# A change to a kernel

A Trainium2 kernel in raw Bass. Each change is traced through the code before it is run; then its result is given, and at the end why.

## The inputs

From the reference program:

~~~python
kernel_name = 'mk_dlrm_tower_d1_rec_r8_ae8b43'
~~~

The reference program's inputs, by name, type and shape:

~~~text
dense_ctx: float32 [512, 16]
ids: int32 [512, 39]
tbl_0: float32 [12500, 16]
tbl_1: float32 [12500, 16]
tbl_2: float32 [1000, 16]
tbl_3: float32 [1250, 16]
tbl_4: float32 [1250, 16]
tbl_5: float32 [1000, 16]
tbl_6: float32 [1250, 16]
tbl_7: float32 [125000, 16]
tbl_8: float32 [125000, 16]
tbl_9: float32 [1000, 16]
tbl_10: float32 [125000, 16]
tbl_11: float32 [125000, 16]
tbl_12: float32 [1250, 16]
tbl_13: float32 [125000, 16]
tbl_14: float32 [1250, 16]
tbl_15: float32 [1000, 16]
tbl_16: float32 [1250, 16]
tbl_17: float32 [12500, 16]
tbl_18: float32 [1000, 16]
tbl_19: float32 [12500, 16]
tbl_20: float32 [125000, 16]
tbl_21: float32 [1250, 16]
tbl_22: float32 [1250, 16]
tbl_23: float32 [12500, 16]
tbl_24: float32 [1000, 16]
tbl_25: float32 [1000, 16]
tbl_26: float32 [12500, 16]
tbl_27: float32 [1250, 16]
tbl_28: float32 [12500, 16]
tbl_29: float32 [125000, 16]
tbl_30: float32 [125000, 16]
tbl_31: float32 [12500, 16]
tbl_32: float32 [125000, 16]
tbl_33: float32 [125000, 16]
tbl_34: float32 [1250, 16]
tbl_35: float32 [12500, 16]
tbl_36: float32 [12500, 16]
tbl_37: float32 [1250, 16]
tbl_38: float32 [1000, 16]
W_top1: float32 [400, 512]
b_top1: float32 [512]
W_top2: float32 [512, 256]
b_top2: float32 [256]
W_top3: float32 [256, 1]
L0_rec_W0: float32 [128, 1521]
L0_rec_b0: float32 [128]
L0_rec_W1: float32 [128, 4992]
L0_rec_b1: float32 [128]
L0_rec_W2: float32 [128, 4992]
L0_rec_b2: float32 [128]
~~~

## The kernel

This version passes the check below. Parts that the changes do not touch are left out, as marked.

~~~python
from contextlib import ExitStack
import numpy as np
import concourse.bass as bass
from concourse import mybir
F32 = mybir.dt.float32
F32R = mybir.dt.float32r
I32 = mybir.dt.int32
ALU = mybir.AluOpType
ACT = mybir.ActivationFunctionType
AX_X = mybir.AxisListType.X
VOCABS = [12500, 12500, 1000, 1250, 1250, 1000, 1250, 125000, 125000, 1000, 125000, 125000, 1250,
          125000, 1250, 1000, 1250, 12500, 1000, 12500, 125000, 1250, 1250, 12500, 1000, 1000, 12500,
          1250, 12500, 125000, 125000, 12500, 125000, 125000, 1250, 12500, 12500, 1250, 1000]
B, FIELDS, D, H = 512, 39, 16, 128
CTX = 16
N1, N2 = 512, 256
COLS = B * D
CW = 512
CHUNKS = COLS // CW
CB = CW // D
HALF_CHUNKS = CHUNKS // 2
# ... lines 22 to 27 stand in the diff
QT = -(-SHIFTS // SPT)
QT_LAST = (SPT - 1) * FIELDS
X_ROWS = FIELDS + SPT * QT - 1
DUP = X_ROWS - FIELDS
XC = X_ROWS * CW
GF = 512 // H
GROUPS = -(-FIELDS // GF)
D_GROUPS = (1, 4, 6, 9)
A_GROUPS = (0, 2, 3, 5, 7, 8)
ND, NA = len(D_GROUPS), len(A_GROUPS)
D_RING, A_RING = 2, 3
# ... lines 39 to 41 left out
PARTS = [(0, HALF_CHUNKS), (HALF_CHUNKS, CHUNKS - 4), (CHUNKS - 4, CHUNKS)]
PART_AT = {HALF_CHUNKS: 0, CHUNKS - 1: 1}
FPG = 128 // CB
GATHERS = -(-FIELDS // FPG)
HALF_G = GATHERS // 2
LAST_G = CB * (FIELDS - FPG * (GATHERS - 1))
FPG0 = 128 // BLK_B
GATHERS0 = -(-FIELDS // FPG0)
X_ROWS0 = FIELDS + FPG0 * (GATHERS0 - 1)
# ... lines 51 to 64 stand in the diff
LATE_HIGH_X1_AT, LATE_LOW_X1_AT = (3, 2), (3, 2)
PRODUCTS_AT = {(0, 3): (0,), (1, 0): (1,), (1, 2): (2,), (1, 3): (3,), (2, 0): (4, 5), (2, 2): (6,)}
LATE_PRODUCTS_AT = {(1, 0): (0,), (1, 2): (1, 2), (1, 3): (3,), (2, 0): (4,), (2, 2): (5,), (2, 3): (6,)}
FIRST_TILES = 4
ROWS_AT, LATE_ROWS_AT = (0, 5), (1, 0)
LATE = (1,)
# ... lines 71 to 77 stand in the diff
FIRST_DIAG_AT = {(0, 1): 1, (1, 1): 2, (1, 3): 3}
FIRST_PRODUCTS_AT = {(0, 2): 2, (0, 3): 3}
SECOND_PRODUCTS_AT = {(2, 2): (0,), (2, 3): (1, 2), (3, 0): (3, 4), (3, 1): (5, 6)}
WARM_UP = 8
GATHER_AT = ((0, 1), (0, 3), (1, 1), (1, 2), (1, 3), (2, 1), (2, 3), (3, 1), (3, 2), (3, 3))
FIRST_GATHER_AT = 3 * ((0, 3),) + 3 * ((1, 3),) + 4 * ((2, 3),) + ((3, 0), (3, 1), (3, 2)) + 2 * ((3, 3),)
W2_LOADS = HALF_CHUNKS - 1
# ... lines 85 to 93 left out
def is_late(n):
    return isinstance(n, int) and n in LATE
def is_zero(count):
    return isinstance(count, int) and count == 0
# ... lines 98 to 100 left out
def build(nc, picks0, picks, tables, x_first, x_rows, w0a, w0b, w1, w2, biases, b1_row, ctx_in, wt1, wt1c, bt1, wt2, bt2, wt3,
          ident_in, mask_in, out):
    with ExitStack() as stack:
        def sb(name, shape, dt=F32):
            return stack.enter_context(nc.sbuf_tensor(name, shape, dt))
# ... lines 106 to 109 left out
        picks0_sb, picks_sb = sb("picks0_sb", [128, PICKS0], I32), sb("picks_sb", [128, PICKS], I32)
        ids0_sb = picks0_sb[:, 0:BLKS * GATHERS0].rearrange("p (i g) -> p i g", g=GATHERS0)
        bases0_sb, bases_sb = picks0_sb[:, BLKS * GATHERS0:PICKS0], picks_sb[:, CHUNKS * GATHERS:PICKS]
        ids_sb = picks_sb[:, 0:CHUNKS * GATHERS].rearrange("p (a g) -> p a g", g=GATHERS)
        rows0 = sb("rows0", [128, BLKS, GATHERS0], I32)
        rows_now = sb("rows_now", [128, 2, GATHERS], I32)
        passed = sb("passed", [128, 1], I32)
        emb0 = sb("emb0", [128, BLKS, GATHERS0, D])
        emb = sb("emb", [128, BUFS, GATHERS, D])
        w0_sb = sb("w0_sb", [PK, QT, H])
        w1_hi = sb("w1_hi", [128, FIELDS, H], F32R)
        w1_lo = sb("w1_lo", [128, FIELDS, H], F32R)
        w2_sb = sb("w2_sb", [128, FIELDS, H])
        bias_sb = sb("bias_sb", [128, 3])
        bias0d = sb("bias0d", [128, 1])
        bias2d = sb("bias2d", [128, 1])
        b1_rows = sb("b1_rows", [128, H])
        no_bias = sb("no_bias", [128, H])
        bt1_sb = sb("bt1_sb", [128, N1 // 128])
# ... lines 129 to 135 stand in the diff
        x1_hi = sb("x1_hi", [128, 2, CW], F32R)
        x1_lo = sb("x1_lo", [128, 2, CW], F32R)
# ... lines 138 to 145 stand in the diff
        w0b_sb = g_sb[0:PK, 0:QT, H:2 * H]
        h1 = products[:, 0:N1 // 128, :]
        h2 = products[:, N1 // 128:N1 // 128 + N2 // 128, :]
        y_sb = products[0:1, N1 // 128 + N2 // 128, :]
        wt1_sb = shifted[:, 0:3, :]
        wt2_sb = shifted[:, 3:5, :].rearrange("p a (t n) -> p (a t) n", n=N2)
        wt1c_sb, ctx_sb = shifted[0:CTX, 5, :], shifted[0:CTX, 6, :]
        quad_ps, g_ps = ps("quad_ps"), ps("g_ps")
        xt_ps, z3_ps = quad_ps[:, 0:BLKS * FIELDS], quad_ps[:, 256:512]
        rows_ps = ps("rows_ps")
# ... lines 156 to 162 left out
        first_products, first_summed, first_diag = sem("first_products"), sem("first_summed"), sem("first_diag")
        gathered = [[sem(f"gathered_{half}{buf}") for buf in range(BUFS)] for half in ("first", "second")]
# ... lines 165 to 174 left out
        z1_summed, z1_biased = sem("z1_summed"), sem("z1_biased")
        transposed, xt_ready = sem("transposed"), sem("xt_ready")
        diag_copied = [sem("diag_copied_first"), sem("diag_copied_second")]
# ... lines 178 to 180 left out
        x2t_ready = sem("x2t_ready")
        g_ready, g_stored = sem("g_ready"), sem("g_stored")
        z3_ready, z3_stored = sem("z3_ready"), sem("z3_stored")
# ... lines 184 to 187 left out
        def buf_of(m):
            return 0 if isinstance(m, int) and m == 1 else 1
        def gathers_until(m):
            return 16 * HALF_G * (1 if isinstance(m, int) and m < 2 else m - 1)
        def stored(m):
            return m + BLKS
        @block.gpsimd
        def _(pool):
            def pick_rows(m, u):
                ids_now = ids_sb[:, bass.ds(m, 1), :].rearrange("p a g -> p (a g)")
                if not (isinstance(m, int) and m < 3):
                    pool.wait_ge(gathered[1][buf_of(m - 2)], gathers_until(m - 2))
                nc.gpsimd.tensor_tensor(rows_now[:, u, :], ids_now, bases_sb, ALU.add).then_inc(rows_picked, 1)
                pool.wait_ge(rows_picked, m)
                nc.gpsimd.tensor_tensor(passed[:, :], bases_sb[:, 0:1], bases_sb[:, 0:1], ALU.add)
            def gather(m, u, g):
                parts, half, buf = 128 if g < GATHERS - 1 else LAST_G, g // HALF_G, buf_of(m)
                if g in (0, HALF_G):
                    if not (isinstance(m, int) and m < 3):
                        pool.wait_ge(written[half], 32 * (m - 1))
                    if half == 0:
                        pick_rows(m, u)
                    elif not (isinstance(m, int) and m < 3):
                        nc.gpsimd.tensor_tensor(passed[:, :], bases_sb[:, 0:1], bases_sb[:, 0:1], ALU.add)
                nc.gpsimd.indirect_dma_start(
                    out=emb[0:parts, buf, g, :], out_offset=None, in_=tables[:, :],
                    in_offset=bass.IndirectOffsetOnAxis(ap=rows_now[0:parts, u, g:g + 1], axis=0),
                ).then_inc(gathered[half][buf], 16)
            def gather_first(i, g):
                parts = 128 if g < GATHERS0 - 1 else LAST_G0
                nc.gpsimd.indirect_dma_start(
                    out=emb0[0:parts, i, g, :], out_offset=None, in_=tables[:, :],
                    in_offset=bass.IndirectOffsetOnAxis(ap=rows0[0:parts, i, g:g + 1], axis=0),
                ).then_inc(first_gathered[i], 16)
            def add(n, i, k):
# ... lines 223 to 226 left out
                if k == ADDS - KEEP and not is_zero(q):
                    pool.wait_ge(x2t_ready, q)
                now, more = 2 + GF * (k % KEEP), 2 + GF * (KEEP + k)
                to = parts[:, i % 2, now:now + GF, :]
                if k >= ADDS - KEEP:
                    to = left[:, :, now:now + GF].rearrange("p h k -> p k h")
                nc.gpsimd.tensor_tensor(to, parts[:, i % 2, now:now + GF, :], parts[:, i % 2, more:more + GF, :],
                                        ALU.add).then_inc(pool_added, 1)
            def body(n, order=(), at=GATHER_AT):
                for i in range(BLKS):
                    for k in range(ADDS):
                        add(n, i, k)
                        for place, (m, u, g) in zip(at, order):
                            if place == (i, k):
                                gather(m, u, g)
            def ahead(n, u, last=False):
                order = [(n + 2, u, g) for g in range(HALF_G, GATHERS)]
                return order if last else order + [(n + 3, 1 - u, g) for g in range(HALF_G)]
            pool.wait_ge(ids0_loaded, 16)
            bases0 = bases0_sb.unsqueeze(1).to_broadcast([128, BLKS, GATHERS0])
            nc.gpsimd.tensor_tensor(rows0[:, :, :], ids0_sb, bases0, ALU.add).then_inc(first_picked, 1)
            pool.wait_ge(first_picked, 1)
            nc.gpsimd.tensor_tensor(passed[:, :], bases0_sb[:, 0:1], bases0_sb[:, 0:1], ALU.add)
# ... lines 250 to 257 left out
            with pool.Fori(1, CHUNKS // 2 - 2) as h:
                for u in range(2):
                    body(2 * h + u, ahead(2 * h + u, u))
            body(CHUNKS - 4, ahead(CHUNKS - 4, 0))
            body(CHUNKS - 3, ahead(CHUNKS - 3, 1, last=True))
            with pool.Fori(CHUNKS - 2, CHUNKS) as n:
                body(n)
        @block.sync
        def _(sp):
            def value(count):
                return count if isinstance(count, int) else sp.snap(sp.to_reg(count))
            def write_first(i):
                sp.wait_ge(first_gathered[i], 16 * GATHERS0)
                def write(row, g0, g1, parts):
                    dst = bass.AP(x_first.tensor, (i * X_ROWS0 + row) * 128, [[D, parts], [FPG0 * 128, g1 - g0], [1, D]])
                    sp.dma_start(dst, emb0[0:parts, i, g0:g1, :]).then_inc(first_written[i], 16)
# ... lines 274 to 276 left out
            def load_first(i):
                sp.wait_ge(first_written[i], 48)
                cols = slice(128 * i, 128 * (i + 1))
                for s in range(SPT):
                    rows = slice(FIELDS * s, FIELDS * (s + 1))
                    src = bass.AP(x_first.tensor, (i * X_ROWS0 + s * QT) * 128, [[128, FIELDS], [128, QT], [1, 128]])
                    sp.dma_start(shifted[rows, :, cols], src).then_inc(first_loaded[i], 16)
                    if i > 0:
                        src = bass.AP(x_first.tensor, i * X_ROWS0 * 128, [[128, FIELDS], [1, 128]])
                        sp.dma_start(rows3[rows, cols], src).then_inc(first_loaded[i], 16)
            def write_x(m, half):
                buf, there = buf_of(m), value(gathers_until(m))
                sp.wait_ge(gathered[half][buf], there)
                def write(row, g0, g1, parts):
                    dst = bass.AP(x_rows.tensor, m * XC + row * CW, [[D, parts], [FPG * CW, g1 - g0], [1, D]])
                    sp.dma_start(dst, emb[0:parts, buf, g0:g1, :]).then_inc(written[half], 16)
                if half == 0:
# ... lines 294 to 298 left out
            def load_x(m):
                all_written = value(32 * m)
                sp.wait_ge(written[0], all_written)
                sp.wait_ge(written[1], all_written)
                if isinstance(m, int) and m == 1:
                    sp.wait_ge(first_products, BLKS)
                    sp.wait_ge(transposed, BLKS)
                else:
                    before, multiplied = value(stored(m - 1)), value(QT * (m - 1))
                    sp.wait_ge(transposed, before)
                    sp.wait_ge(products_ready, multiplied)
                for half, (t0, t1) in enumerate(((0, FIRST_TILES), (FIRST_TILES, QT))):
                    for s in reversed(range(SPT)):
                        rows = slice(FIELDS * s, FIELDS * (s + 1))
                        src = bass.AP(x_rows.tensor, m * XC + (s * QT + t0) * CW, [[CW, FIELDS], [CW, t1 - t0], [1, CW]])
                        sp.dma_start(shifted[rows, t0:t1, :], src).then_inc(x_loaded[half], 16)
                        if half == 0 and s == SPT - 1:
                            for common in range(SPT):
                                rows = slice(FIELDS * common, FIELDS * (common + 1))
# ... lines 318 to 330 stand in the diff
            sp.dma_start(ident[:, :], ident_in).then_inc(small_loaded, 16)
            sp.dma_start(mask[:, :], mask_in).then_inc(small_loaded, 16)
            sp.dma_start(b1_rows[:, :], b1_row.to_broadcast([128, H])).then_inc(small_loaded, 16)
            for i in range(BLKS):
                write_first(i)
                load_first(i)
            write_x(1, 0)
# ... lines 338 to 342 left out
            late = ((bt1_sb[:, :], bt1), (bt2_sb[:, :], bt2), (wt3_sb[:, :], wt3))
            for dst, src in late:
                sp.dma_start(dst, src).then_inc(late_loaded, 16)
            def load_w2(j, count):
                sp.dma_start(w2_sb[:, bass.ds(j, count), :], w2[:, bass.ds(j, count), :]).then_inc(late_loaded, 16)
            def body(n, u, w2_at=None, loading=True, writing=True):
                copy_diag(n, u, 0)
                copy_diag(n, u, 1)
                if w2_at is not None:
# ... lines 352 to 359 left out
            with sp.Fori(1, HALF_CHUNKS // 2) as h:
                for u in range(2):
                    body(2 * h + u, u, ((2 * h + u) * W2_STEP - (2 * W2_STEP - W2_FIRST), W2_STEP))
            with sp.Fori(HALF_CHUNKS // 2, CHUNKS // 2 - 2) as h:
                for u in range(2):
                    body(2 * h + u, u)
            body(CHUNKS - 4, 0)
            body(CHUNKS - 3, 1, writing=False)
            body(CHUNKS - 2, 0, loading=False, writing=False)
            body(CHUNKS - 1, 1, loading=False, writing=False)
            sp.wait_ge(products_ready, QT * (CHUNKS - 1))
            for dst, src in ((wt1_sb, wt1), (wt1c_sb, wt1c), (wt2_sb, wt2), (ctx_sb, ctx_in)):
                sp.dma_start(dst, src).then_inc(mlp_loaded, 16)
            sp.wait_ge(mlp_stored, N1 // 128 + N2 // 128 + 1)
            sp.dma_start(out, y_sb[:, :]).then_inc(out_written, 16)
            sp.wait_ge(out_written, 16)
        @block.vector
        def _(dve):
            def multiply_l0(m, t):
                dve.wait_ge(rows_ready, m)
                dve.wait_ge(x_loaded[t >= FIRST_TILES], 16 * SPT * m)
                if isinstance(m, int) and m == 1:
# ... lines 382 to 384 left out
                nc.vector.tensor_tensor(products[0:PK, t, :], shifted[0:PK, t, :], rows_ps[0:PK, :], ALU.mult
                                        ).then_inc(products_ready, 1)
            def multiply_first(i):
                dve.wait_ge(first_loaded[i], 32 * SPT)
                cols = slice(128 * i, 128 * (i + 1))
                rows = rows3[:, cols].unsqueeze(1).to_broadcast([PK, QT, 128])
                nc.vector.tensor_tensor(products[0:PK, :, cols], shifted[0:PK, :, cols], rows, ALU.mult
                                        ).then_inc(first_products, 1)
            def low_first(i):
                dve.wait_ge(x1_hi_ready, i + 1)
                cols = slice(128 * i, 128 * (i + 1))
                nc.vector.scalar_tensor_tensor(x1_lo[:, 0, cols], quad_ps[:, cols], bias_sb[:, 0:1],
                                               x1_hi[:, 0, cols].bitcast(F32), ALU.add, ALU.subtract
# ... lines 398 to 405 stand in the diff
                nc.vector.scalar_tensor_tensor(x1_lo[:, u, :], quad_ps[:, :], bias_sb[:, 0:1],
                                               x1_hi[:, u, :].bitcast(F32), ALU.add, ALU.subtract
                                               ).then_inc(x1_lo_ready, 1)
            def sum_x1(n):
                nc.vector.tensor_reduce(z[:, 0, bass.ds(n * CB, CB)], quad_ps[:, :].rearrange("p (b d) -> p b d", d=D),
                                        AX_X, ALU.add).then_inc(z1_summed, 1)
            def add_group(n, u, i, d):
                q = BLKS * n + i
                dve.wait_ge(d_filled, ND * q + d + 1)
                if d == 0:
                    if is_zero(n):
                        dve.wait_ge(xt_ready, i + 1)
                    elif i == 0:
                        dve.wait_ge(xt_ready, stored(n))
                    if not (isinstance(q, int) and q < 2):
                        dve.wait_ge(x2t_ready, q - 1)
                for at, j in enumerate(fields_of(D_GROUPS[d])):
                    k = (D_ENDS[d - 1] if d else 0) + at
# ... lines 424 to 427 left out
                    if k >= NDF - 2:
                        now = left[:, :, k % 2]
                        if k == NDF - 2 and not is_zero(q):
                            dve.wait_ge(x2t_ready, q)
                    nc.vector.scalar_tensor_tensor(now, d_ps[d % D_RING][:, H * at:H * (at + 1)], xt[:, u, i, j:j + 1],
                                                   before, ALU.mult, ALU.add).then_inc(vector_added, 1)
            def reduce_parts(n, i):
                q = BLKS * n + i
# ... lines 436 to 444 stand in the diff
                        add_group(0, 0, i, d)
                        if i < BLKS - 1 and d == 1:
                            low_first(i + 1)
                        if (i, d) in FIRST_DIAG_AT:
                            diag_first(FIRST_DIAG_AT[i, d])
                        if i > 0 and d == FIRST_REDUCE_AT:
# ... lines 451 to 457 left out
            def body(n, u, last=False):
                late = is_late(n)
                low_x1_at = (PART_LOW_X1_AT if isinstance(n, int) and n in PART_AT else
                             LATE_LOW_X1_AT if late else LOW_X1_AT)
                products_at = LATE_PRODUCTS_AT if late else PRODUCTS_AT
                for i in range(BLKS):
                    for d in range(ND):
                        add_group(n, u, i, d)
                        if d == (FIRST_REDUCE_AT if i == 0 and isinstance(n, int) and n == 1 else REDUCE_AT):
# ... lines 467 to 469 left out
                        if last and (i, d) == BIAS_Z1_AT:
                            dve.wait_ge(z1_summed, CHUNKS)
                            nc.vector.tensor_scalar(z[:, 0, :], z[:, 0, :], bias0d[:, :], None, ALU.add
                                                    ).then_inc(z1_biased, 1)
                        if (i, d) == low_x1_at and not last:
                            low_x1(n + 1, 1 - u)
                        if not last:
# ... lines 477 to 485 left out
            nc.vector.tensor_scalar(bias0d[:, :], bias_sb[:, 0:1], float(D), None, ALU.mult)
            nc.vector.tensor_scalar(bias2d[:, :], bias_sb[:, 2:3], float(D), None, ALU.mult
                                    ).then_inc(bias_ready, 1)
            dve.wait_ge(w0_loaded, 32)
            nc.vector.tensor_tensor(w0_sb[:, :, :], w0_sb[:, :, :], w0b_sb, ALU.add).then_inc(w0_ready, 1)
# ... lines 491 to 505 left out
            with dve.Fori(HALF_CHUNKS // 2 + 1, CHUNKS // 2 - 1) as h:
                for u in range(2):
                    body(2 * h + u, u)
            body(CHUNKS - 2, 0)
            body(CHUNKS - 1, 1, last=True)
            reduce_parts(CHUNKS - 1, BLKS - 1)
        @block.tensor
        def _(pe):
            def layer0(m, t):
                pe.wait_ge(products_ready, QT * (m - 1) + t + 1)
                rows = PK if t < QT - 1 else QT_LAST
                nc.tensor.matmul(quad_ps[:, :], w0_sb[0:rows, t, :], products[0:rows, t, :],
                                 start=(t == 0), stop=(t == QT - 1)).then_inc(products_used, 1)
            def transpose(bank, i):
                return nc.tensor.transpose(bank[:, FIELDS * i:FIELDS * (i + 1)],
                                           rows3[0:FIELDS, 128 * i:128 * (i + 1)], ident[:, :])
            def transposes():
                for i in range(BLKS):
                    mm = transpose(xt_ps, i)
                mm.then_inc(transposed, 1)
            def layer0_first(i):
                pe.wait_ge(first_products, i + 1)
                cols = slice(128 * i, 128 * (i + 1))
                for t in range(QT):
                    rows = PK if t < QT - 1 else QT_LAST
                    mm = nc.tensor.matmul(quad_ps[:, cols], w0_sb[0:rows, t, :], products[0:rows, t, cols],
                                          start=(t == 0), stop=(t == QT - 1))
                mm.then_inc(first_summed, 1)
            def transpose_first(i):
                pe.wait_ge(first_loaded[i], 32 * SPT)
                if i in FIRST_BATCHES:
                    pe.wait_ge(first_diag, i)
                transpose(rows_ps, i).then_inc(transposed, 1)
            def layer1(n, u, i, g, transposing=False, starting=False, ending=False, g_of=None):
                q = BLKS * n + i
                fields = fields_of(g)
                if g in D_GROUPS:
                    d = D_GROUPS.index(g)
                    bank, filled = d_ps[d % D_RING], d_filled
                    if d >= D_RING:
                        pe.wait_ge(vector_added, NDF * q + D_ENDS[d - D_RING])
                    elif not is_zero(q):
                        pe.wait_ge(vector_added, NDF * (q - 1) + D_ENDS[ND - D_RING + d])
                else:
                    a = A_GROUPS.index(g)
                    bank, filled = a_ps[(NA * i + a) % A_RING], a_filled
                    if a >= A_RING or not is_zero(q):
                        pe.wait_ge(staged_ready, NA * q + a - A_RING + 1)
                def multiply(x, w, start=False, stop=False):
                    return nc.tensor.matmul(bank[:, 0:H * len(fields)], x[:, u, 128 * i:128 * (i + 1)],
                                            w[:, fields[0]:fields[-1] + 1, :].rearrange("p j h -> p (j h)"),
                                            start=start, stop=stop)
                if is_zero(q) and g in W1_PART_AT:
                    pe.wait_ge(w1_hi_ready, W1_PART_AT[g] + 1)
                multiply(x1_hi, w1_hi, start=True)
                if is_zero(q) and g in W1_PART_AT:
# ... lines 562 to 580 stand in the diff
                    pe.wait_ge(x1_lo_ready, i + 1)
# ... lines 582 to 597 stand in the diff
                    pe.wait_ge(z3_stored, part)
                for j in range(FIELDS):
                    mm = nc.tensor.matmul(z3_ps[:, 0:(c1 - c0) * CB], w2_sb[:, j, :],
                                          g_sb[:, j, c0 * CB - base:c1 * CB - base],
                                          start=(j == 0), stop=(j == FIELDS - 1))
                mm.then_inc(z3_ready, 1)
            def first_body():
                for i in range(BLKS):
                    for g in range(GROUPS):
# ... lines 607 to 613 stand in the diff
                        if (i, g) in SECOND_L0_AT:
                            layer0(1, SECOND_L0_AT[i, g])
                        for ahead in FIRST_TRANSPOSE_AT.get((i, g), ()):
                            transpose_first(ahead)
# ... lines 618 to 640 stand in the diff
                            transposes()
                        if not last and (i, g) in l0_at:
                            if part is not None and l0_at[i, g] == 0:
# ... lines 644 to 650 stand in the diff
            pe.wait_ge(small_loaded, 64)
            transpose_first(0)
            pe.wait_ge(w0_ready, 1)
            layer0_first(0)
            pe.wait_ge(diag_set, 1)
            pe.wait_ge(x1_hi_ready, 1)
            first_body()
            pe.wait_ge(x1_hi_ready, stored(1))
# ... lines 659 to 664 left out
            with pe.Fori(HALF_CHUNKS // 2 + 1, CHUNKS // 2 - 1) as h:
                for u in range(2):
                    body(2 * h + u, u)
            body(CHUNKS - 2, 0)
            body(CHUNKS - 1, 1, last=True)
            banks = [rows_ps, d_ps[0], d_ps[1], a_ps[0]]
            last_q = BLKS * CHUNKS - 1
            pe.wait_ge(mlp_loaded, 16 * 4)
            pe.wait_ge(z1_biased, 1)
            def mlp1(mt, rows):
                cols = slice(128 * mt, 128 * (mt + 1))
# ... lines 676 to 682 stand in the diff
                nc.tensor.matmul(banks[mt][:, :], wt1c_sb[:, 128 * mt:128 * (mt + 1)], ctx_sb[:, :],
# ... lines 684 to 693 stand in the diff
            for mt in range(N1 // 128):
                mlp1(mt, 2).then_inc(mlp_ready, 1)
            for mt in range(N2 // 128):
                for kt in range(N1 // 128):
                    if mt == 0:
                        pe.wait_ge(mlp_stored, kt + 1)
                    mm = nc.tensor.matmul(a_ps[1 + mt][:, :], wt2_sb[:, kt, 128 * mt:128 * (mt + 1)], h1[:, kt, :],
                                          start=(kt == 0), stop=(kt == N1 // 128 - 1))
                mm.then_inc(mlp_ready, 1)
            for kt in range(N2 // 128):
                pe.wait_ge(mlp_stored, N1 // 128 + kt + 1)
                mm = nc.tensor.matmul(g_ps[0:1, :], wt3_sb[:, kt:kt + 1], h2[:, kt, :],
                                      start=(kt == 0), stop=(kt == N2 // 128 - 1))
            mm.then_inc(mlp_ready, 1)
        @block.scalar
        def _(act):
            def high_x1(n, u):
                act.wait_ge(products_used, QT * n)
                nc.scalar.activation(x1_hi[:, u, :], quad_ps[:, :], ACT.Identity, bias=bias_sb[:, 0:1]
                                     ).then_inc(x1_hi_ready, 1)
            def high_first(i):
                act.wait_ge(first_summed, i + 1)
                cols = slice(128 * i, 128 * (i + 1))
                nc.scalar.activation(x1_hi[:, 0, cols], quad_ps[:, cols], ACT.Identity, bias=bias_sb[:, 0:1]
                                     ).then_inc(x1_hi_ready, 1)
            def store_xt_first(i):
                act.wait_ge(transposed, FIRST_BATCHES[i])
                nc.scalar.copy(xt[:, 0, i, :], rows_ps[:, FIELDS * i:FIELDS * (i + 1)]).then_inc(xt_ready, 1)
            def store_xt(n, u):
                act.wait_ge(transposed, stored(n))
                if not (isinstance(n, int) and n < 2):
                    act.wait_ge(vector_added, NDF * BLKS * (n - 1))
                    if isinstance(n, int) and n == 2:
                        act.wait_ge(first_diag, BLKS)
                    else:
                        act.wait_ge(diag_copied[0], 16 * BLK_B * (n - 2))
                        act.wait_ge(diag_copied[1], 16 * BLK_B * (n - 2))
                nc.scalar.copy(xt[:, u, :, :], xt_ps.rearrange("p (i j) -> p i j", j=FIELDS)).then_inc(xt_ready, 1)
            def store_rows(m):
                act.wait_ge(rows_loaded, 16 * SPT * m)
                if isinstance(m, int) and m == 1:
                    act.wait_ge(first_diag, BLKS)
                else:
                    act.wait_ge(products_ready, QT * (m - 1))
                nc.scalar.copy(rows_ps[0:PK, :], rows3[:, :]).then_inc(rows_ready, 1)
            def stage(n, u, i, a):
                q = BLKS * n + i
                act.wait_ge(a_filled, NA * q + a + 1)
                if a == 0:
                    if i == 0 and not is_zero(n):
                        act.wait_ge(xt_ready, stored(n))
                    if not (isinstance(q, int) and q < 2):
                        act.wait_ge(x2t_ready, q - 1)
                for at, j in enumerate(fields_of(A_GROUPS[a])):
                    last = nc.scalar.activation(parts[:, i % 2, 2 + GF * a + at, :],
# ... lines 749 to 760 stand in the diff
                nc.scalar.activation(z[:, 2, cols], z3_ps[:, 0:cols.stop - cols.start], ACT.Identity, bias=bias2d[:, :]
                                     ).then_inc(z3_stored, 1)
            def first_body():
                for i in range(BLKS):
                    for a in range(NA):
                        stage(0, 0, i, a)
                        for ahead in FIRST_STORE_XT_AT.get((i, a), ()):
                            store_xt_first(ahead)
                        if i < BLKS - 1 and a == FIRST_HIGH_X1_AT:
                            high_first(i + 1)
                        if (i, a) == SECOND_ROWS_AT:
# ... lines 772 to 780 stand in the diff
                part = PART_AT.get(n) if isinstance(n, int) else None
                late = is_late(n)
                high_x1_at = PART_HIGH_X1_AT if part is not None else LATE_HIGH_X1_AT if late else HIGH_X1_AT
                for i in range(BLKS):
                    for a in range(NA):
                        stage(n, u, i, a)
                        if (i, a) == (LATE_ROWS_AT if late else ROWS_AT) and not last:
# ... lines 788 to 801 stand in the diff
            def split_w1(part):
                j0, j1 = W1_PARTS[part], W1_PARTS[part + 1]
                act.wait_ge(w1_loaded[part], 16)
                nc.scalar.copy(w1_hi[:, j0:j1, :], w1_sb[:, j0:j1, :]).then_inc(w1_hi_ready, 1)
            nc.scalar.dma_start(w0_sb[:, :, :], w0a).then_inc(w0_loaded, 16)
            nc.scalar.dma_start(w0b_sb, w0b).then_inc(w0_loaded, 16)
            load_w1(0)
            load_w1(1)
            act.wait_ge(small_loaded, 64)
            for i in range(BLKS):
                last = nc.scalar.copy(diag[:, i, :, FIELDS], mask[:, :])
            last.then_inc(diag_set, 1)
            split_w1(0)
            act.wait_ge(first_written[0], 48)
            for s in range(SPT):
                src = bass.AP(x_first.tensor, 0, [[128, FIELDS], [1, 128]])
# ... lines 818 to 827 left out
            with act.Fori(1, HALF_CHUNKS // 2) as h:
                for u in range(2):
                    body(2 * h + u, u, 0)
            body(HALF_CHUNKS, 0, 1, half_before=0)
            body(HALF_CHUNKS + 1, 1, 1)
            with act.Fori(HALF_CHUNKS // 2 + 1, CHUNKS // 2 - 1) as h:
                for u in range(2):
# ... lines 835 to 841 stand in the diff
                act.wait_ge(mlp_ready, mt + 1)
                nc.scalar.activation(h1[:, mt, :], banks[mt][:, :], ACT.Relu, bias=bt1_sb[:, mt:mt + 1]
                                     ).then_inc(mlp_stored, 1)
            for mt in range(N2 // 128):
                act.wait_ge(mlp_ready, N1 // 128 + mt + 1)
                nc.scalar.activation(h2[:, mt, :], a_ps[1 + mt][:, :], ACT.Relu, bias=bt2_sb[:, mt:mt + 1]
                                     ).then_inc(mlp_stored, 1)
            act.wait_ge(mlp_ready, N1 // 128 + N2 // 128 + 1)
            nc.scalar.copy(y_sb[:, :], g_ps[0:1, :]).then_inc(mlp_stored, 1)
def kernel(**inputs):
    import concourse.bacc as bacc
    from concourse.bass_utils import run_bass_kernel_spmd
    a = {k: np.asarray(v) for k, v in inputs.items()}
    ids = np.zeros((GATHERS * FPG, B), np.int32)
    ids[:FIELDS] = a["ids"].T
    ids = ids.reshape(GATHERS, FPG, CHUNKS, CB).transpose(1, 3, 2, 0).reshape(128, CHUNKS, GATHERS)
    first = np.zeros(GATHERS * FPG, np.int32)
    first[:FIELDS] = np.concatenate([[0], np.cumsum(VOCABS)[:-1]])
    bases = np.repeat(first.reshape(GATHERS, FPG).T, CB, axis=0)
    padded = np.zeros((GATHERS0 * FPG0, CB), np.int32)
    padded[:FIELDS] = a["ids"].T[:, :CB]
    ids0 = padded.reshape(GATHERS0, FPG0, BLKS, BLK_B).transpose(1, 3, 2, 0).reshape(128, BLKS * GATHERS0)
    first0 = np.zeros(GATHERS0 * FPG0, np.int32)
    first0[:FIELDS] = first[:FIELDS]
    bases0 = np.repeat(first0.reshape(GATHERS0, FPG0).T, BLK_B, axis=0)
    picks0 = np.concatenate([ids0, bases0], axis=1)
    picks = np.concatenate([ids.reshape(128, CHUNKS * GATHERS), bases], axis=1)
    tables = np.concatenate([a[f"tbl_{f}"] for f in range(FIELDS)], axis=0)
    w0 = a["L0_rec_W0"].reshape(H, FIELDS, FIELDS)
    j = np.arange(FIELDS)[None, :, None]
    s = QT * np.arange(SPT)[:, None, None] + np.arange(QT)[None, None, :]
    k = (j + s) % FIELDS
    j = np.broadcast_to(j, k.shape)
    w0a = w0[:, j, k].transpose(1, 2, 3, 0).reshape(PK, QT, H)
# ... lines 876 to 882 stand in the diff
        "biases": np.stack([a[f"L0_rec_b{i}"] for i in range(3)], axis=1),
        "b1_row": a["L0_rec_b1"][None, :],
        "ctx_in": a["dense_ctx"].T,
        "wt1": a["W_top1"][:3 * 128].reshape(3, 128, N1).transpose(1, 0, 2), "wt1c": a["W_top1"][3 * 128:],
        "bt1": a["b_top1"].reshape(N1 // 128, 128).T,
        "wt2": a["W_top2"].reshape(N1 // 128, 128, N2).transpose(1, 0, 2),
        "bt2": a["b_top2"].reshape(N2 // 128, 128).T, "wt3": a["W_top3"].reshape(N2 // 128, 128).T,
        "ident_in": np.eye(FIELDS, dtype=np.float32), "mask_in": mask,
    }
    arrays = {f"{k}_dram": np.ascontiguousarray(v) for k, v in arrays.items()}
# ... lines 893 to 896 left out
    aps["x_rows"] = nc.dram_tensor("x_rows", (CHUNKS, XC), F32, kind="Internal").ap()
# ... lines 898 to 901 left out
~~~

## The check

Each version is built for the chip and then run in the instruction-level simulator with its race detector on. The run must end, and the outputs must be finite and agree with the reference within bounds. A version can fail by a data race, a semaphore race, a deadlock, NaN or inf, wrong values, a read of memory that it has not written, or a refusal by the build. The simulator fills memory that was never written with NaN and refuses most reads of bytes that still belong to an earlier tile.

## Change 1, to the kernel above

~~~diff
--- before.py
+++ after.py
@@ -22,6 +22,8 @@
 HB = B // 2
 BLK_B = 128 // D
 BLKS = CW // 128
+PAIRS = BLKS // 2
+HALF_B = BLK_B // 2
 SHIFTS = FIELDS // 2 + 1
 SPT = 128 // FIELDS
 PK = SPT * FIELDS
@@ -51,14 +53,13 @@
 LAST_G0 = BLK_B * (FIELDS - FPG0 * (GATHERS0 - 1))
 PICKS0, PICKS = BLKS * GATHERS0 + GATHERS0, CHUNKS * GATHERS + GATHERS
 BUFS = 2
-L0_AT = {(1, 5): 0, (1, 7): 1, (2, 1): 2, (2, 3): 3, (2, 5): 4, (2, 8): 5, (3, 0): 6}
+L0_AT = {(1, 7): 0, (1, 9): 1, (2, 1): 2, (2, 3): 3, (2, 5): 4, (2, 8): 5, (3, 0): 6}
 PART_L0_AT = {(1, 8): 0, (2, 0): 1, (2, 2): 2, (2, 5): 3, (2, 8): 4, (3, 0): 5, (3, 2): 6}
 LATE_L0_AT = {(1, 7): 0, (2, 0): 1, (2, 1): 2, (2, 3): 3, (2, 5): 4, (3, 0): 5, (3, 2): 6}
-TRANSPOSE_AT, LATE_TRANSPOSE_AT = (0, 9), (1, 2)
-STORE_XT_AT, LATE_STORE_XT_AT = (1, 0), (1, 2)
-LAYER2_AT, STORE_Z3_AT = (1, 2), (1, 1)
-G_AT, STORE_G_AT = {(1, 9): 0, (2, 9): 1, (3, 9): 2}, {(1, 5): 0, (2, 5): 1, (3, 5): 2}
-LAST_G_AT, STORE_LAST_G_AT = (1, 1), (1, 0)
+TRANSPOSE_AT, STORE_XT_AT = (1, 3), (1, 2)
+LAYER2_AT, STORE_Z3_AT = (1, 6), (1, 3)
+G_AT, STORE_G_AT = (3, 3), {(3, 3): 0, (3, 4): 1}
+LAST_G_AT, STORE_LAST_G_AT = (1, 0), {(1, 0): 1, (1, 1): 0}
 REDUCE_AT, FIRST_REDUCE_AT = 1, 2
 HIGH_X1_AT, LOW_X1_AT, SUM_X1_AT, BIAS_Z1_AT = (3, 0), (3, 1), (0, 0), (1, 2)
 PART_HIGH_X1_AT, PART_LOW_X1_AT = (3, 2), (3, 2)
@@ -71,7 +72,7 @@
 FIRST_TRANSPOSE_AT, FIRST_STORE_XT_AT = {(0, 4): (1,), (1, 4): (2, 3)}, {(0, 2): (1,), (1, 2): (2, 3)}
 FIRST_BATCHES = (1, 2, 4, 4)
 FIRST_L0_AT, FIRST_HIGH_X1_AT = 5, 3
-FIRST_G_AT, FIRST_STORE_G_AT = {(2, 6): 0, (3, 2): 1, (3, 9): 2}, {(2, 4): 0, (3, 1): 1, (3, 5): 2}
+FIRST_G_AT, FIRST_STORE_G_AT = (3, 8), (3, 5)
 SECOND_TRANSPOSE_AT, SECOND_STORE_XT_AT, SECOND_ROWS_AT = (2, 7), (2, 5), (2, 4)
 SECOND_L0_AT = {(3, 1): 0, (3, 2): 1, (3, 3): 2, (3, 4): 3, (3, 5): 4, (3, 6): 5, (3, 7): 6}
 SECOND_HIGH_X1_AT, FIRST_SUM_X1_AT = (3, 4), (2, 1)
@@ -129,7 +130,7 @@
         bt2_sb = sb("bt2_sb", [128, N2 // 128])
         wt3_sb = sb("wt3_sb", [128, N2 // 128])
         ident = sb("ident", [FIELDS, FIELDS])
-        mask = sb("mask", [128, BLK_B])
+        mask = sb("mask", [128, HALF_B])
         shifted = sb("shifted", [128, QT, CW])
         rows3 = sb("rows3", [PK, CW])
         products = sb("products", [128, QT, CW])
@@ -138,8 +139,8 @@
         xt = sb("xt", [128, 2, BLKS, FIELDS])
         parts = sb("parts", [128, 2, 2 + NA * GF, H])
         left = sb("left", [128, H, PARTS_LEFT])
-        x2t = sb("x2t", [128, 2, H])
-        diag = sb("diag", [128, BLKS, BLK_B, FIELDS + 1])
+        x2t = sb("x2t", [128, BLKS, H])
+        diag = sb("diag", [128, BLKS, HALF_B, FIELDS + 1])
         g_sb = sb("g_sb", [128, FIELDS, HB])
         z = sb("z", [128, 3, B])
         w1_sb = g_sb[:, :, 0:H]
@@ -318,13 +319,13 @@
                                 src = bass.AP(x_rows.tensor, m * XC, [[CW, FIELDS], [1, CW]])
                                 sp.dma_start(rows3[rows, :], src).then_inc(rows_loaded, 16)
             def copy_diag(n, u, pair):
-                transposed_now, taken_before = value(stored(n)), value(BLKS * (n - 1) + 2 * pair + 2)
+                transposed_now, taken_before = value(stored(n)), value(PAIRS * (n - 1) + pair + 1)
                 sp.wait_ge(xt_ready, transposed_now)
                 sp.wait_ge(g_ready, taken_before)
                 blks = slice(2 * pair, 2 * pair + 2)
                 for b in range(BLK_B):
                     rows = slice(D * b, D * (b + 1))
-                    sp.dma_start(diag[rows, blks, b, 0:FIELDS], xt[rows, u, blks, :]).then_inc(diag_copied[pair], 16)
+                    sp.dma_start(diag[rows, blks, b % HALF_B, 0:FIELDS], xt[rows, u, blks, :]).then_inc(diag_copied[pair], 16)
             sp.dma_start(picks0_sb[:, :], picks0).then_inc(ids0_loaded, 16)
             sp.dma_start(picks_sb[:, :], picks).then_inc(ids_loaded, 16)
             sp.dma_start(bias_sb[:, :], biases).then_inc(small_loaded, 16)
@@ -398,8 +399,8 @@
                                                ).then_inc(x1_lo_ready, 1)
             def diag_first(i):
                 dve.wait_ge(xt_ready, FIRST_BATCHES[i])
-                x = rows_ps[:, FIELDS * i:FIELDS * (i + 1)].unsqueeze(1).to_broadcast([128, BLK_B, FIELDS])
-                at = mask[:, :].unsqueeze(2).to_broadcast([128, BLK_B, FIELDS])
+                x = rows_ps[:, FIELDS * i:FIELDS * (i + 1)].unsqueeze(1).to_broadcast([128, HALF_B, FIELDS])
+                at = mask[:, :].unsqueeze(2).to_broadcast([128, HALF_B, FIELDS])
                 nc.vector.tensor_tensor(diag[:, i, :, 0:FIELDS], x, at, ALU.mult).then_inc(first_diag, 1)
             def low_x1(n, u):
                 dve.wait_ge(x1_hi_ready, stored(n))
@@ -436,9 +437,9 @@
                 dve.wait_ge(staged_ready, NA * (q + 1))
                 dve.wait_ge(vector_added, NDF * (q + 1))
                 dve.wait_ge(pool_added, ADDS * (q + 1))
-                if not (isinstance(q, int) and q < 2):
-                    dve.wait_ge(g_ready, q - 1)
-                nc.vector.tensor_reduce(x2t[:, i % 2, :], left[:, :, :], AX_X, ALU.add).then_inc(x2t_ready, 1)
+                if not is_zero(n):
+                    dve.wait_ge(g_ready, PAIRS * (n - 1) + i // 2 + 1)
+                nc.vector.tensor_reduce(x2t[:, i, :], left[:, :, :], AX_X, ALU.add).then_inc(x2t_ready, 1)
             def first_body():
                 for i in range(BLKS):
                     for d in range(ND):
@@ -562,19 +563,22 @@
                     pe.wait_ge(w1_lo_ready, W1_PART_AT[g] + 1)
                 elif g_of:
                     if is_zero(g_of[0]):
-                        pe.wait_ge(first_diag, g_of[1] + 1)
+                        pe.wait_ge(first_diag, 2 * g_of[1] + 2)
                     else:
-                        pe.wait_ge(diag_copied[g_of[1] // 2], 16 * BLK_B * g_of[0])
+                        pe.wait_ge(diag_copied[g_of[1]], 16 * BLK_B * g_of[0])
                 elif transposing:
                     pe.wait_ge(rows_loaded, 16 * SPT * (n + 1))
                 elif starting:
                     pe.wait_ge(xt_ready, stored(n + 1))
                 multiply(x1_hi, w1_lo)
                 if g_of:
-                    if not is_zero(BLKS * g_of[0] + g_of[1]):
-                        pe.wait_ge(g_stored, BLKS * g_of[0] + g_of[1])
+                    if not is_zero(PAIRS * g_of[0] + g_of[1]):
+                        pe.wait_ge(g_stored, 2 * (PAIRS * g_of[0] + g_of[1]))
                 elif transposing:
-                    pe.wait_ge(z1_summed, n + 1)
+                    if is_zero(n):
+                        pe.wait_ge(z1_summed, 1)
+                    else:
+                        pe.wait_ge(g_stored, 2 * PAIRS * n - 1)
                 elif ending:
                     pe.wait_ge(x1_hi_ready, i + 2 if is_zero(n) and i < BLKS - 1 else stored(n + 1))
                 elif is_zero(n) and g == 0:
@@ -582,16 +586,23 @@
                 elif i == 0 and g == 0:
                     pe.wait_ge(x1_lo_ready, stored(n))
                 multiply(x1_lo, w1_hi, stop=True).then_inc(filled, 1)
-            def g_block(n, i):
-                q = BLKS * n + i
-                pe.wait_ge(x2t_ready, q + 1)
-                nc.tensor.matmul(g_ps[:, 0:(FIELDS + 1) * BLK_B], x2t[:, i % 2, :],
-                                 diag[:, i, :, :].rearrange("p b j -> p (b j)"),
-                                 start=True, stop=True).then_inc(g_ready, 1)
+            def g_pair(n, pair):
+                for i in (2 * pair, 2 * pair + 1):
+                    for r in range(2):
+                        rows = slice(64 * r, 64 * r + 64)
+                        bank = g_ps if r == 0 else rows_ps if pair == 0 else quad_ps
+                        at = HALF_B * (FIELDS + 1) * (i % 2)
+                        if i == 2 * pair and r == 0:
+                            pe.wait_ge(x2t_ready, BLKS * n + 2 * pair + 2)
+                        elif i == 2 * pair and pair == 1 and not (isinstance(n, int) and n == CHUNKS - 1):
+                            pe.wait_ge(z1_summed, n + 2)
+                        mm = nc.tensor.matmul(bank[:, at:at + HALF_B * (FIELDS + 1)], x2t[rows, i, :],
+                                              diag[rows, i, :, :].rearrange("p b j -> p (b j)"), start=True, stop=True)
+                mm.then_inc(g_ready, 1)
             def layer2(part):
                 c0, c1 = PARTS[part]
                 base = 0 if c0 < HALF_CHUNKS else HB
-                pe.wait_ge(g_stored, BLKS * c1)
+                pe.wait_ge(g_stored, 2 * PAIRS * c1)
                 if part == 0:
                     pe.wait_ge(late_loaded, 16 * (3 + W2_LOADS))
                 else:
@@ -607,7 +618,7 @@
                         transposing = (i, g) == SECOND_TRANSPOSE_AT
                         starting = SECOND_L0_AT.get((i, g)) == 0
                         ending = i < BLKS - 1 and g == GROUPS - 2
-                        g_of = (0, FIRST_G_AT[i, g]) if (i, g) in FIRST_G_AT else None
+                        g_of = (0, 0) if (i, g) == FIRST_G_AT else None
                         layer1(0, 0, i, g, transposing, starting, ending, g_of)
                         if transposing:
                             transposes()
@@ -618,23 +629,22 @@
                         if i < BLKS - 1 and g == FIRST_L0_AT:
                             layer0_first(i + 1)
                         if g_of:
-                            g_block(*g_of)
+                            g_pair(*g_of)
             def body(n, u, last=False):
                 part = PART_AT.get(n) if isinstance(n, int) else None
                 late = is_late(n)
                 l0_at = LATE_L0_AT if late else PART_L0_AT if part is not None else L0_AT
-                transpose_at = LATE_TRANSPOSE_AT if late else TRANSPOSE_AT
                 for i in range(BLKS):
                     for g in range(GROUPS):
-                        transposing = not last and (i, g) == transpose_at
+                        transposing = not last and (i, g) == TRANSPOSE_AT
                         starting = not last and l0_at.get((i, g)) == 0
                         ending = not last and (i, g) == (BLKS - 1, GROUPS - 2)
-                        g_of = (n, G_AT[i, g]) if (i, g) in G_AT else None
-                        if (i, g) == LAST_G_AT:
-                            g_of = n - 1, BLKS - 1
+                        g_of = (n, 0) if (i, g) == G_AT else (n - 1, 1) if (i, g) == LAST_G_AT else None
                         if part is not None and (i, g) == LAYER2_AT:
                             if not last:
                                 pe.wait_ge(xt_ready, stored(n + 1))
+                            else:
+                                pe.wait_ge(g_stored, 2 * PAIRS * n - 1)
                             layer2(part)
                         layer1(n, u, i, g, transposing, starting, ending, g_of)
                         if transposing:
@@ -644,7 +654,7 @@
                                 pe.wait_ge(z3_stored, part + 1)
                             layer0(n + 1, l0_at[i, g])
                         if g_of:
-                            g_block(*g_of)
+                            g_pair(*g_of)
             pe.wait_ge(w1_loaded[0], 16)
             for _ in range(WARM_UP):
                 nc.tensor.matmul(g_ps[:, :], w1_sb[:, 0, :], w1_sb[:, 0:GF, :], start=True, stop=True)
@@ -676,7 +686,9 @@
                 return nc.tensor.matmul(banks[mt][:, :], wt1_sb[:, rows, cols], z[:, rows, :],
                                         start=False, stop=(rows == 2))
             for mt in range(N1 // 128):
-                if mt == 1:
+                if mt == 0:
+                    pe.wait_ge(g_stored, 2 * (PAIRS * CHUNKS - 1))
+                elif mt == 1:
                     pe.wait_ge(vector_added, NDF * (last_q + 1))
                 elif mt == 3:
                     pe.wait_ge(staged_ready, NA * (last_q + 1))
@@ -684,10 +696,9 @@
                                  start=True, stop=False)
                 mlp1(mt, 0)
             pe.wait_ge(diag_copied[1], 16 * BLK_B * (CHUNKS - 1))
-            pe.wait_ge(g_stored, last_q)
-            g_block(CHUNKS - 1, BLKS - 1)
+            g_pair(CHUNKS - 1, 1)
             layer2(2)
-            pe.wait_ge(g_stored, BLKS * CHUNKS)
+            pe.wait_ge(g_stored, 2 * PAIRS * CHUNKS)
             for mt in range(N1 // 128):
                 mlp1(mt, 1)
             pe.wait_ge(z3_stored, 3)
@@ -749,12 +760,15 @@
                                                 a_ps[(NA * i + a) % A_RING][:, H * at:H * (at + 1)],
                                                 ACT.Copy, scale=xt[:, u, i, j:j + 1])
                 last.then_inc(staged_ready, 1)
-            def store_g(n, i, half):
-                col = n * CB + i * BLK_B
-                act.wait_ge(g_ready, BLKS * n + i + 1)
-                g = g_ps[:, 0:(FIELDS + 1) * BLK_B].rearrange("p (b j) -> p j b", b=BLK_B)
-                nc.scalar.copy(g_sb[:, :, bass.ds(col - half * HB, BLK_B)], g[:, 0:FIELDS, :])
-                nc.scalar.copy(z[:, 1, bass.ds(col, BLK_B)], g[:, FIELDS, :]).then_inc(g_stored, 1)
+            def store_g(n, pair, r, half):
+                col = n * CB + 2 * pair * BLK_B
+                act.wait_ge(g_ready, PAIRS * n + pair + 1)
+                bank = g_ps if r == 0 else rows_ps if pair == 0 else quad_ps
+                g = bank[:, 0:2 * HALF_B * (FIELDS + 1)].rearrange("p (i b j) -> p j i b", i=2, b=HALF_B)
+                to = g_sb[:, :, bass.ds(col - half * HB, 2 * BLK_B)].rearrange("p j (i r b) -> p j i r b", i=2, r=2)
+                nc.scalar.copy(to[:, :, :, r, :], g[:, 0:FIELDS, :, :])
+                z2 = z[:, 1, bass.ds(col, 2 * BLK_B)].rearrange("p (i r b) -> p i r b", i=2, r=2)
+                nc.scalar.copy(z2[:, :, r, :], g[:, FIELDS, :, :]).then_inc(g_stored, 1)
             def store_z3(part):
                 cols = slice(PARTS[part][0] * CB, PARTS[part][1] * CB)
                 act.wait_ge(z3_ready, part + 1)
@@ -772,9 +786,10 @@
                             store_rows(1)
                         if (i, a) == SECOND_STORE_XT_AT:
                             store_xt(1, 1)
-                        if (i, a) in FIRST_STORE_G_AT:
+                        if (i, a) == FIRST_STORE_G_AT:
                             act.wait_ge(w1_lo_ready, 3)
-                            store_g(0, FIRST_STORE_G_AT[i, a], 0)
+                            store_g(0, 0, 0, 0)
+                            store_g(0, 0, 1, 0)
                         if (i, a) == SECOND_HIGH_X1_AT:
                             high_x1(1, 1)
             def body(n, u, half, last=False, half_before=None):
@@ -788,14 +803,14 @@
                             store_rows(n + 1)
                         if part is not None and (i, a) == STORE_Z3_AT:
                             store_z3(part)
-                        if (i, a) == (LATE_STORE_XT_AT if late else STORE_XT_AT) and not last:
+                        if (i, a) == STORE_XT_AT and not last:
                             store_xt(n + 1, 1 - u)
                         if (i, a) == high_x1_at and not last:
                             high_x1(n + 1, 1 - u)
-                        if (i, a) == STORE_LAST_G_AT:
-                            store_g(n - 1, BLKS - 1, half if half_before is None else half_before)
+                        if (i, a) in STORE_LAST_G_AT:
+                            store_g(n - 1, 1, STORE_LAST_G_AT[i, a], half if half_before is None else half_before)
                         if (i, a) in STORE_G_AT:
-                            store_g(n, STORE_G_AT[i, a], half)
+                            store_g(n, 0, STORE_G_AT[i, a], half)
             def load_w1(part):
                 j0, j1 = W1_PARTS[part], W1_PARTS[part + 1]
                 nc.scalar.dma_start(w1_sb[:, j0:j1, :], w1[:, j0:j1, :]).then_inc(w1_loaded[part], 16)
@@ -835,7 +850,8 @@
                     body(2 * h + u, u, 1)
             body(CHUNKS - 2, 0, 1)
             body(CHUNKS - 1, 1, 1, last=True)
-            store_g(CHUNKS - 1, BLKS - 1, 1)
+            store_g(CHUNKS - 1, 1, 0, 1)
+            store_g(CHUNKS - 1, 1, 1, 1)
             store_z3(2)
             banks = [rows_ps, d_ps[0], d_ps[1], a_ps[0]]
             for mt in range(N1 // 128):
@@ -876,7 +892,7 @@
     w0b = w0[:, k, j].transpose(1, 2, 3, 0).reshape(PK, QT, H).copy()
     w0b[:FIELDS, 0] = 0
     by_j = lambda w: w.reshape(H, FIELDS, H).transpose(2, 1, 0)
-    mask = (np.arange(128)[:, None] // D == np.arange(BLK_B)[None, :]).astype(np.float32)
+    mask = (np.arange(128)[:, None] // D % HALF_B == np.arange(HALF_B)[None, :]).astype(np.float32)
     arrays = {
         "picks0": picks0, "picks": picks, "tables": tables, "w0a": w0a, "w0b": w0b,
         "w1": by_j(a["L0_rec_W1"]), "w2": by_j(a["L0_rec_W2"]),
~~~

### Trace

1. Hunks in order.
- Constants: PAIRS=2, HALF_B=4. Slots for L0, transpose, store_xt, layer2, z3 and G change; FIRST_G_AT is one slot.
- Tiles: mask [128,4], x2t [128,4,128], diag [128,4,4,40].
- copy_diag: wait on g_ready counted per pair, index `b % HALF_B`. diag_first: width 4.
- reduce_parts: g_ready wait per pair, slot `x2t[:, i, :]`.
- layer1 waits: first_diag, diag_copied, g_stored, and for `transposing` g_stored.
- g_block becomes g_pair: four matmuls of 64 rows into g_ps and rows_ps (pair 0) or quad_ps (pair 1). layer2 waits on `2 * PAIRS * c1`.
- PE bodies and tail waits. store_g split by r, two g_stored increments per pair. Host mask modulo 4.

2. Numbers. CHUNKS=16, CB=32, BLKS=4, BLK_B=8, QT=7, GROUPS=10. g_ready rises by 1 per pair (2 per chunk, 32 in all), g_stored by 2 per pair (4 per chunk, 64 in all).

3. Is the arithmetic the same? Partition p = 16b+d. The mask is 1 where (p//16)%4 == b', so rows 0-63 hold batches 0-3 and rows 64-127 batches 4-7 in four columns. copy_diag writes `diag[rows, blks, b % HALF_B, 0:FIELDS]`; the other columns keep the zeros from diag_first, and column 39 holds the mask. The product over 64 rows is therefore G for four batches. Column order in the bank is i*160 + b*40 + j; store_g reads `(i b j)` and writes `(i r b)`, that is col + 8i + 4r + b, which is the batch number. For n=15, pair 1, col=496, minus 256 is 240..255, inside g_sb. Shapes match: [128,39,2,4] both sides, [128,2,4] for z. Each has three free dims, inside the 4-D layout. Closed.

4. Operands of the matmuls: x2t[64r:64r+64, i, :] is 64x128, diag is 64x160, and the output is 128x160 at column 0 or 160, so 320 of 512 fp32 in one bank. Start partition 64 is a permitted row tile. Could two row tiles meet in one bank? The Trainium skill's PSUM page says different row tiles may not write one bank at once. Order is r=0 to g_ps, r=1 to the other bank, r=0 to g_ps, r=1 to the other: each bank sees one row tile within the pair. The only narrower neighbour is the transpose (39 rows, low tile) into quad_ps at (1,3), which comes after a g_stored wait (step 7). `start=True` of the second matmul clears the bank's bits but not data, and nothing accumulates later. Closed.

5. rows_ps as target of g_pair(n,0) at (3,3). Earlier users: ACT store_rows(n+1) writes it and DVE multiply_l0(n+1,0..6) reads it. Can PE overwrite early? layer0(n+1,6) stands at (3,0), (3,2) or (3,2), before (3,3), and waits `products_ready, QT * (m - 1) + t + 1` = 7n+7. In chunk 0, tile 6 is at (3,7) and G at (3,8). For n=15 the last multiply_l0 reads were closed by layer0(15,6) in chunk 14. ACT reads rows_ps in store_g(n,0,1) at (3,4), in chunk 0 at (3,5). The next writer up to n=13, store_rows(n+2), is on ACT too, behind waits for `a_filled` of matmuls that PE issued after waiting for `staged_ready` of a stage later than this read; for n=14 it is g_pair(15,0), which waits g_stored 60. In the tail, banks[0] is rows_ps, and mt==0 waits g_stored 62 = 2*31, the end of pair 0 of chunk 15. Closed.

6. quad_ps as target of g_pair(n-1,1) at (1,0) of body n. It holds the layer-0 sum of chunk n, read by high_x1, low_x1 and sum_x1. The r==1 branch waits `z1_summed, n + 2` with the argument n-1, so n+1, the sum of chunk n. sum_x1 follows low_x1 on DVE, which itself waited on x1_hi_ready. The call of sum_x1 is in left-out lines; SUM_X1_AT is (0,0), and the previous transpose waited for the same count at (0,9), so it does not depend on PE reaching (1,0). For n=15, z1_summed 16 is awaited by BIAS_Z1_AT in body 15, which fits. Closed.

7. Who reuses quad_ps next? The transpose at (1,3) waits g_stored 4n-1. Counts before body n: pair 0 of chunk n-1 ends at 4n-2. STORE_LAST_G_AT gives r=1 at (1,0), so 4n-1 is precisely the quad_ps read; r=0 makes 4n at (1,1). All increments come from ACT in order, so no other increment meets the wait. At n=0, `z1_summed, 1` stands instead, and no pair 1 exists yet. Closed.

8. z3_ps is quad_ps[:, 256:512], which overlaps G columns 256..319. Body 8: layer2(0) at (1,6) follows the transpose, xt_ready 13 and g_stored 32 (pair 1 of chunk 7). Body 15 has no transpose, and there the added `g_stored, 2 * PAIRS * n - 1` = 59 covers it. layer2(2) waits 64. What of g_pair(15,1), which skips the z1_summed wait, against ACT reading z3 part 1? store_z3(1) is at ACT (1,3) of chunk 15; PE waited for g_stored 62, raised by ACT at (3,4) of chunk 15, later in the same FIFO. Ordered.

9. g_ps. g_pair(n,0) waits g_stored 4n, g_pair(n-1,1) waits 4n-2: in both cases the pair before has been read in full. The tail uses 62. Final MLP use of g_ps follows mlp_stored. Closed.

10. x2t and diag reuse. reduce_parts(n,i) waits g_ready 2(n-1)+i//2+1: for (5,0) it is 9, pair 0 of chunk 4; for (5,3) 10, pair 1 of chunk 4. copy_diag(5,pair) waits 9 or 10, the same pairs. First use needs none, as slots are distinct. g_ready fires on the last matmul, and the TensorE page has MATMULs complete in program order. diag readers: first_diag 2 and 4; diag_copied[pair] 128n, eight DMAs at 16 each. store_xt still waits for both pairs' copies. Closed.

11. Could the order deadlock? Body n: PE at (1,0) needs x2t_ready 4n. reduce_parts(n-1,3) runs on DVE at (0,1), or (0,2) when n=1, and waits g_ready 2n-2, raised in body n-1 at (1,0). ACT (1,0) stages g=0, then waits g_ready 2n, raised right after layer1(1,0). PE (1,3) waits ACT (1,0). ACT store_xt at (1,2) needs a_filled of g=3, which PE issues just before the transposes. PE (3,3) needs x2t_ready 4n+2 from DVE (2,1); ACT (3,3) needs g=5, later than g_pair. Layer2 at PE (1,6) against store_z3 at ACT (1,3): g=5 is already filled and, in chunk 8, store_xt at (1,2) is done. No cycle.

12. SP: copy_diag(n,1) waits g_ready 2n, now at (1,0) instead of (1,1). Loads two chunks ahead follow from `body(CHUNKS - 3, 1, writing=False)` still loading, so rows_loaded n+1 at (1,3) does not depend on it. Body 1: ACT does store_rows(2) before store_g(0,1,1) at (1,0); PE at (1,3) waits rows_loaded 2 anyway. Part of load_x's call sites is left out, but the new order is no tighter than the old (1,1), (1,2).

13. g_sb reuse: the first store_g keeps `w1_lo_ready, 3`. store_g(8,0,...) at (3,3) overwrites half 0 after store_z3(0), hence after layer2(0)'s z3_ready. The loss of a read before write: diag_set and first_diag cover all 160 columns. Space: diag loses 2,560 bytes per partition, x2t gains 1,024.

14. Weighing: no fault found. The riskiest new access is the r=1 write of pair 1 to quad_ps, closed by `pe.wait_ge(z1_summed, n + 2)` before it and `g_stored, 2 * PAIRS * n - 1` after it. What remains is the tail write on quad_ps, ordered through ACT's FIFO, and the 64-row fp32 operands. Forecast: it passes.

Verdict before the run: it passes the check (chance of passing: 83 in 100).

### Result

The version passed the check. It also gave the right result on a Trainium2 chip.

## Why change 1 passed

A near version failed with a data race:

~~~text
PsumBankConflict: PSUM bank conflict (core 0): PE WRITE(quad_ps) and the earlier Activation READ(quad_ps) both use PSUM bank 0, partitions 0-31, and nothing orders them: the earlier instruction is Activation instruction #1655 and engine PE is only synchronized with Activation instructions through #1653.
Prior Instruction I-9157 : ACT TensorCopy out=[dt.float32@z_set+980:[[1536, 128], [8, 2], [1, 4]]] in=[dt.float32@quad_ps_set+39:[[512, 128], [40, 8]]]  update:S[g_stored]++1
[cut]
~~~

From that version to this one:

~~~diff
--- before.py
+++ after.py
@@ -644,4 +644,6 @@
                             if not last:
                                 pe.wait_ge(xt_ready, stored(n + 1))
+                            else:
+                                pe.wait_ge(g_stored, 2 * PAIRS * n - 1)
                             layer2(part)
                         layer1(n, u, i, g, transposing, starting, ending, g_of)
@@ -685,5 +687,7 @@
                                         start=False, stop=(rows == 2))
             for mt in range(N1 // 128):
-                if mt == 1:
+                if mt == 0:
+                    pe.wait_ge(g_stored, 2 * (PAIRS * CHUNKS - 1))
+                elif mt == 1:
                     pe.wait_ge(vector_added, NDF * (last_q + 1))
                 elif mt == 3:
@@ -693,5 +697,4 @@
                 mlp1(mt, 0)
             pe.wait_ge(diag_copied[1], 16 * BLK_B * (CHUNKS - 1))
-            pe.wait_ge(g_stored, 2 * (PAIRS * CHUNKS - 1))
             g_pair(CHUNKS - 1, 1)
             layer2(2)
~~~

The easiest place to break was `quad_ps` in the last chunk. It now holds pair 1's r=1 product as well as the layer-0 sum, the transposes and `z3_ps`. The Trainium skill's PSUM page says the chip does not arbitrate two engines on one bank and quadrant, so a semaphore must order them.

In chunks 1 to 14 the `transposing` branch waits for `g_stored, 2 * PAIRS * n - 1`; chunk 0 follows no pair 1. Chunk 15 has no transposes, and its `layer2(1)` waits on `g_stored` only for 2 * 2 * 12 = 48.

The near version's message names ACT reading `quad_ps` into `z_set+980`. Row 1 of `z` starts at 512, leaving 468 = 464 + 4, which is `store_g(14, 1, 1, 1)`, run at ACT (1, 0) of chunk 15. The PE write is not printed in full, but the code leaves only `layer2(1)` writing `z3_ps` at (1, 6): chunk 15 has no transposes and no layer 0, and the later writes of `quad_ps` come after the wait for 62 in both versions. The added `else` waits for 2 * 2 * 15 - 1 = 59, the increment on that very read.

The other differing lines move the wait for 62 ahead of the first top-layer matmul, which writes `rows_ps` as `banks[0]`. Without that, it was unordered with `store_g(15, 0, 1, 1)` reading `rows_ps`: likely a second race, not run.

The trace in hindsight. Step 8 decided it: 59 covers `layer2(1)` in chunk 15. Step 5 closed the `rows_ps` tail with 62.

Step 3 is false in "Each has three free dims" for the `z` copy, which has two, as the message prints; nothing rests on it.

Step 4 is false in "The only narrower neighbour is the transpose": the tail's `wt1c_sb` matmul has 16 rows and writes `rows_ps` after `g_pair(15, 0)`; the wait for 62 orders it.

Step 6 is false in "the previous transpose waited for the same count at (0,9)" for chunk 1, where `LATE_TRANSPOSE_AT` was (1, 2), and for chunk 15, which had no transposes. Its slot for `sum_x1` rests on left-out lines, as does step 12 on loading.

The pass settles, for the simulator, the tail write and the 64-row operands left open in step 14; the separate chip run gave the right result too.

To carry over. When a product moves into a PSUM bank that later steps reuse, check the last iteration and the tail separately: a step skipped there, such as the transposes, takes its wait with it.
